# A change to a kernel

A Trainium2 kernel in Tile for eight cores. Each change is traced through the code before it is run; then its result is given, and at the end why.

## The inputs

From the reference program:

~~~python
kernel_name = 'mk_seq_preln_d1_jaxref_r4_c894bc'
~~~

The reference program's inputs, by name, type and shape, before any split over the cores:

~~~text
L0_attn_x: bfloat16 [4, 2048, 256]
L0_attn_wq: bfloat16 [256, 256]
L0_attn_bq: bfloat16 [256]
L0_attn_wk: bfloat16 [256, 256]
L0_attn_bk: bfloat16 [256]
L0_attn_wv: bfloat16 [256, 256]
L0_attn_bv: bfloat16 [256]
L0_attn_wo: bfloat16 [256, 256]
L0_attn_bo: bfloat16 [256]
L0_ffn_Wg: bfloat16 [8, 256, 256]
L0_ffn_Wu: bfloat16 [8, 256, 256]
L0_ffn_Wd: bfloat16 [8, 256, 256]
L0_ffn_Wr: bfloat16 [256, 8]
L0_ffn_temperature: bfloat16 [1]
~~~

## The kernel

This version passes the check below.

~~~python
from concourse import bass, mybir
F32 = mybir.dt.float32
BF16 = mybir.dt.bfloat16
I32 = mybir.dt.int32
ALU = mybir.AluOpType
ACTF = mybir.ActivationFunctionType
ENG = mybir.EngineType
GOLDEN_CENTER = 0.36787944117144233
GOLDEN_LOWER = 0.5 - 0.28768207245178085
GOLDEN_UPPER = 0.5
def input_shard_spec():
    return {"L0_attn_x": (("core_a", "core_b"), None, None)}
MANUAL = {ENG.PE, ENG.DVE, ENG.Activation, ENG.Pool}
class Kern:
    CHUNKS = ((0, 256), (256, 256), (512, 256), (768, 128), (896, 128))
    SAFE = (1e-30, 1e25)
    WARM = 10
    KEEP = 1100
    SPILL = 5
    ROOM = 2
    LAG = 2
    def __init__(self, tc, ins, outs):
        self.tc, self.nc = tc, tc.nc
        self.ins, self.out = ins, outs[0]
        self.qa, self.qb, self.due = [], [], []
        self.cols, self.room = 0, 0
        self.post_exp, self.shifted = [], False
        self.late, self.tiny, self.qd, self.scalers, self.downs = [], [], [], [], 0
    def setup(self):
        nc, tc, ins = self.nc, self.tc, self.ins
        cp = self.const
        x = ins["L0_attn_x"]
        g = nc.gpsimd
        self.pid = nc.partition_id()
        self.par = self.pid % 2
        def load(name, shape, src, eng=None):
            t = cp.tile(shape, BF16, name=name)
            (eng or nc.sync).dma_start(out=t[:], in_=src)
            return t
        w2 = lambda n: ins["L0_attn_" + n][:, :].rearrange("(k p) n -> p k n", p=128)
        row = lambda n: ins["L0_attn_" + n][:].rearrange("(o n) -> o n", o=1)
        xin = lambda c: x[0, 512 * c:512 * (c + 1), :].rearrange("(j p) d -> p j d", p=128)
        xs0 = cp.tile([128, 4, 256], BF16, name="x0")
        for h, e in ((0, nc.sync), (1, nc.scalar)):
            e.dma_start(out=xs0[:, 2 * h:2 * h + 2, :], in_=xin(0)[:, 2 * h:2 * h + 2, :])
        self.x_sb = [xs0]
        self.wraw, self.brow = {}, {}
        self.wraw["wk"] = load("wk", [128, 2, 256], w2("wk"), nc.scalar)
        self.wraw["wq"] = load("wq", [128, 2, 256], w2("wq"), nc.sync)
        self.brow["bk"] = load("bk", [1, 256], row("bk"))
        self.brow["bq"] = load("bq", [1, 256], row("bq"))
        self.wraw["wv"] = load("wv", [128, 2, 256], w2("wv"), nc.sync)
        self.brow["bv"] = load("bv", [1, 256], row("bv"))
        for c in (1, 2, 3):
            self.x_sb.append(load(f"x{c}", [128, 4, 256], xin(c)))
        self.bob = load("bob", [128, 256], ins["L0_attn_bo"][:].partition_broadcast(128))
        self.tb = load("tb", [128, 1], ins["L0_ffn_temperature"][:].partition_broadcast(128))
        self.xo = cp.tile([128, 8, 256], BF16, name="xo")
        for i in range(8):
            nc.sync.dma_start(out=self.xo[:, i, :], in_=x[0, bass.ds(self.par + 256 * i, 128, step=2), :])
        self.wo = load("wo", [128, 2, 256], w2("wo"))
        self.wr = load("wr", [128, 2, 8], ins["L0_ffn_Wr"][:, :].rearrange("(k p) n -> p k n", p=128))
        self.wg = cp.tile([128, 8, 2, 256], BF16, name="wg")
        self.wu = cp.tile([128, 8, 2, 256], BF16, name="wu")
        self.wd = cp.tile([128, 8, 2, 256], BF16, name="wd")
        for e2 in range(4):
            for t, n in ((self.wg, "Wg"), (self.wu, "Wu"), (self.wd, "Wd")):
                nc.sync.dma_start(out=t[:, 2 * e2:2 * e2 + 2, :, :],
                                  in_=ins["L0_ffn_" + n][2 * e2:2 * e2 + 2, :, :].rearrange("e (k p) n -> p e k n", p=128))
        self.ident = cp.tile([128, 128], BF16, name="ident")
        g.memset(self.ident[:], 1.0)
        g.affine_select(out=self.ident[:], in_=self.ident[:], compare_op=ALU.is_equal, fill=0.0,
                        base=0, pattern=[[-1, 128]], channel_multiplier=1)
        self.good = cp.tile([128, 16], F32, name="good")
        nc.vector.memset(self.good[:], 1.0)
        self.ones = cp.tile([128, 1], BF16, name="ones")
        nc.vector.memset(self.ones[:], 1.0)
        self.mhalf = cp.tile([128, 4], F32, name="mhalf")
        g.memset(self.mhalf[:], -0.5)
        self.onerow = cp.tile([1, 128], BF16, name="onerow")
        nc.vector.memset(self.onerow[:], 1.0)
        one = cp.tile([1, 1], BF16, name="one")
        nc.vector.memset(one[:], 1.0)
        z = self.zero = cp.tile([128, 512], BF16, name="zero")
        nc.vector.memset(z[:].bitcast(I32), 0)
        w = self.psd.tile([128, 2, 256], F32, name="pd")
        for _ in range(self.WARM):
            self.mm(w[:].rearrange("p a b -> p (a b)"), self.ident[:], z[:], True, True)
        act = cp.tile([1, 1], F32, name="act")
        nc.scalar.activation(out=act[:], in_=one[:], func=ACTF.Exp)
        pt = self.ps.tile([128, 512], F32, name="pbias", tag="gu")
        for m, n in enumerate(("bk", "bq")):
            for q in range(2):
                nc.tensor.matmul(pt[:, 2 * m + q:2 * m + q + 1], self.brow[n][:, 128 * q:128 * (q + 1)], one[:], start=True, stop=True)
        bs = cp.tile([128, 4], F32, name="bs")
        nc.scalar.copy(bs[:], pt[:, 0:4])
        self.bias = {"bk": bs[:, 0:2], "bq": bs[:, 2:4]}
        ip = cp.tile([128, 1], I32, name="ip")
        g.iota(ip[:], pattern=[[0, 1]], base=0, channel_multiplier=1)
        nc.vector.tensor_scalar(out=ip[:], in0=ip[:], scalar1=16, scalar2=None, op0=ALU.bitwise_and)
        self.half = cp.tile([128, 2], F32, name="half")
        nc.vector.tensor_copy(self.half[:, 0:1], ip[:])
        nc.vector.tensor_scalar(out=self.half[:, 1:2], in0=self.half[:, 0:1], scalar1=8.0, scalar2=None, op0=ALU.is_ge)
        nc.vector.tensor_scalar(out=self.half[:, 0:1], in0=self.half[:, 0:1], scalar1=8.0, scalar2=None, op0=ALU.is_lt)
    def init_v(self, c):
        self.nc.gpsimd.memset(self.V[c][:].bitcast(I32)[:, :, :, 8:16], 0x3F803F80)
    def setup_mask(self):
        nc, cp = self.nc, self.const
        g = nc.gpsimd
        it = cp.tile([128, 64], I32, name="it")
        g.iota(it[:], pattern=[[2, 64]], base=0, channel_multiplier=-1)
        two = cp.tile([128, 2], F32, name="two")
        g.memset(two[:, 0:1], 0.0)
        g.memset(two[:, 1:2], 1.0)
        parf = cp.tile([128, 1], F32, name="parf")
        g.tensor_copy(parf[:], two[:, bass.ds(nc.gpsimd.partition_id() % 2, 1)])
        itf = cp.tile([128, 64], F32, name="itf")
        g.tensor_copy(itf[:], it[:])
        self.mask = cp.tile([128, 1, 1, 64], BF16, name="mask")
        g.tensor_scalar(out=self.mask[:, 0, 0, :], in0=itf[:], scalar1=parf[:, 0:1], scalar2=0.0, op0=ALU.add, op1=ALU.is_ge)
    def check(self, rc):
        v, good = self.nc.vector, self.good
        self.tiny.append(lambda: v.scalar_tensor_tensor(out=good[:], in0=rc, scalar=self.SAFE[0], in1=good[:], op0=ALU.is_ge, op1=ALU.mult))
        self.tiny.append(lambda: v.scalar_tensor_tensor(out=good[:], in0=rc, scalar=self.SAFE[1], in1=good[:], op0=ALU.is_le, op1=ALU.mult))
    def fold_bias(self):
        nc, cp = self.nc, self.const
        pb = self.ps.tile([128, 2, 128], F32, name="pb", tag="gu")
        for k in range(2):
            self.mm(pb[:, k, :], self.brow["bv"][:, 128 * k:128 * (k + 1)], self.onerow[:], True, True)
        bv = cp.tile([128, 2, 128], BF16, name="bvc")
        nc.vector.tensor_copy(bv[:], pb[:])
        po = self.ps.tile([128, 256], F32, name="po", tag="gu")
        for k in range(2):
            self.mm(po[:], bv[:, k, :], self.wo[:, k, :], k == 0, k == 1)
        self.bob2 = cp.tile([128, 256], F32, name="bob2")
        nc.vector.tensor_tensor(out=self.bob2[:], in0=po[:], in1=self.bob[:], op=ALU.add)
    def bias_xo(self, i):
        self.nc.gpsimd.tensor_add(self.xo[:, i, :], self.xo[:, i, :], self.bob2[:])
    def setup3(self):
        nc, cp = self.nc, self.const
        tf = cp.tile([128, 1], F32, name="tf")
        tb = self.tb
        nc.vector.tensor_copy(tf[:], tb[:])
        self.tinv = cp.tile([128, 1], F32, name="tinv")
        nc.vector.reciprocal(self.tinv[:], tf[:])
        nc.vector.tensor_scalar(out=self.tinv[:], in0=self.tinv[:], scalar1=0.5, scalar2=None, op0=ALU.mult)
    def ln_stats(self, src, n, name):
        nc, wp = self.nc, self.small
        st = wp.tile([128, n, 6], F32, name=name + "st")
        mv = wp.tile([128, n, 2], F32, name=name + "mv")
        for j in range(n):
            nc.vector.bn_stats(out=st[:, j, :], in_=src(j))
        for j in range(n):
            nc.vector.bn_aggr(out=mv[:, j, :], in_=st[:, j, :])
        v = wp.tile([128, n], F32, name=name + "v")
        nc.gpsimd.tensor_scalar(out=v[:], in0=mv[:, :, 1], scalar1=1.0, scalar2=1e-5, op0=ALU.mult, op1=ALU.add)
        r = wp.tile([128, n], F32, name=name + "r")
        nc.gpsimd.tensor_tensor(out=r[:], in0=v[:], in1=self.mhalf[:, 0:n], op=ALU.pow)
        return mv, r
    def mm(self, out, lhsT, rhs, start, stop, **kw):
        m = lhsT.shape[-1]
        w = m if self.tail else 32
        for r in range(0, m, w):
            self.nc.tensor.matmul(out[r:r + w], lhsT[:, r:r + w], rhs, start=start, stop=stop, **kw)
        self.cols += rhs.free_size()
    def tr(self, out, in_):
        m = in_.shape[-1]
        w = m if self.tail else 32
        for r in range(0, m, w):
            self.nc.tensor.transpose(out[r:r + w], in_[:, r:r + w], self.ident[:])
        self.cols += 128
    def ln_apply(self, src, dst, mv, r, n):
        for j in range(n):
            self.nc.vector.tensor_scalar(out=dst[:, j, :], in0=src(j), scalar1=mv[:, j, 0:1], scalar2=r[:, j:j + 1],
                                         op0=ALU.subtract, op1=ALU.mult)
    def proj0(self):
        nc = self.nc
        x = self.x_sb[0]
        xn = self.work.tile([128, 4, 256], BF16, name="xn")
        st = [self.ln_stats(lambda j: x[:, 2 * h + j, :], 2, "l1") for h in range(2)]
        pts = [self.ps.tile([128, 2, 256], BF16, name="ptr", tag="gu") for h in range(2)]
        for h in range(2):
            mv, r = st[h]
            self.ln_apply(lambda j: x[:, 2 * h + j, :], xn[:, 2 * h:2 * h + 2], mv, r, 2)
            for t in range(2):
                for k in range(2):
                    self.tr(pts[h][:, k, 128 * t:128 * (t + 1)], xn[:, 2 * h + t, 128 * k:128 * (k + 1)])
        self.xn_tiles(0)
        nc.scalar.copy(self.xnT[0][:, :, 0:256], pts[0][:])
        nc.vector.tensor_copy(self.xnT[0][:, :, 256:512], pts[1][:])
        nc.vector.tensor_copy(self.xnTo[0][:], self.xnT[0][:, :, bass.ds(self.par, 256, step=2)])
        self.k_piece(0, 0)()
        self.q_piece(0, 0)()
    @staticmethod
    def head(g, r):
        return 8 * (g // 2) + 2 * r + g % 2
    def k_piece(self, c, m):
        nc = self.nc
        def f():
            pk = self.ps.tile([128, 512], F32, name="pk", tag="gu")
            for k in range(2):
                self.mm(pk, self.wraw["wk"][:, k, 128 * m:128 * (m + 1)], self.xnT[c][:, k, :], k == 0, k == 1)
            if c < 2:
                nc.scalar.activation(out=self.KT[m][c][:], in_=pk[:], func=ACTF.Identity, bias=self.bias["bk"][:, m:m + 1], scale=1.0)
            else:
                nc.vector.tensor_scalar(out=self.KT[m][c][:], in0=pk[:], scalar1=self.bias["bk"][:, m:m + 1], scalar2=None, op0=ALU.add)
        return f
    def q_piece(self, c, m):
        nc = self.nc
        def f():
            pq = self.ps.tile([128, 256], F32, name="pq", tag="gu")
            for k in range(2):
                self.mm(pq, self.wraw["wq"][:, k, 128 * m:128 * (m + 1)], self.xnTo[c][:, k, :], k == 0, k == 1)
            for e in range(2):
                nc.vector.tensor_scalar(out=self.QT[2 * m + e][c][:], in0=pq[:], scalar1=self.bias["bq"][:, m:m + 1],
                                        scalar2=self.half[:, e:e + 1], op0=ALU.add, op1=ALU.mult)
        return f
    def xn_tiles(self, c):
        self.xnT[c] = self.xtp.tile([128, 2, 512], BF16, name="xnT")
        self.xnTo[c] = self.xtp.tile([128, 2, 256], BF16, name="xnTo")
    def v_pieces(self, c):
        nc = self.nc
        def p_v(h):
            def f():
                pv = self.ps.tile([128, 2, 256], F32, name="pv", tag="gu")
                for jj in range(2):
                    j = 2 * h + jj
                    for k in range(2):
                        self.mm(pv[:, jj, :], self.xnT[c][:, k, 128 * j:128 * (j + 1)], self.wraw["wv"][:, k, :], k == 0, k == 1)
                (nc.scalar.copy if c < 2 else nc.vector.tensor_copy)(self.V[c][:, 2 * h:2 * h + 2, :, 0:16], pv[:].rearrange("p j (h i) -> p j h i", i=16))
            return f
        return [p_v(0), p_v(1)]
    def ln_pieces(self, c):
        x = self.x_sb[c]
        st = {}
        def p_st():
            st["mv"], st["r"] = self.ln_stats(lambda j: x[:, j, :], 4, "l1")
        def p_ln():
            self.xn[c] = self.work.tile([128, 4, 256], BF16, name="xn")
            self.ln_apply(lambda j: x[:, j, :], self.xn[c], st["mv"], st["r"], 4)
        return p_st, p_ln
    def tr_piece(self, c):
        nc = self.nc
        def f():
            xn = self.xn[c]
            self.xn_tiles(c)
            pt = self.ps.tile([128, 2, 512], BF16, name="ptr", tag="gu")
            for j in range(4):
                for k in range(2):
                    self.tr(pt[:, k, 128 * j:128 * (j + 1)], xn[:, j, 128 * k:128 * (k + 1)])
            nc.vector.tensor_copy(self.xnT[c][:], pt[:])
            nc.vector.tensor_copy(self.xnTo[c][:], self.xnT[c][:, :, bass.ds(self.par, 256, step=2)])
        return f
    def pairs(self, c):
        q0, n = self.CHUNKS[c]
        d = q0 // 64
        full = lambda js, col: [(j, 0, n, col + n * i) for i, j in enumerate(js)]
        if n == 256:
            res = [([(d + 3, 192, 64, 0), (d, 0, 256, 64)], 320, ((0, 2),)),
                   ([(d + 1, 64, 64, 0), (d + 2, 128, 128, 64), (d + 1, 128, 128, 192)], 320, ((0, 2),))]
            res[0] = (res[0][0][::-1],) + res[0][1:]
            rest = [(j, j + 1) for j in range(0, d, 2)]
        else:
            x = 2 if d % 4 == 2 else 1
            js = list(range(d))
            tail, js = js[d - x:], js[:d - x]
            res = [([(d, 0, 128, 64), (d + 1, 64, 64, 0)] + full(tail, 192), 192 + n * x, ((0, 2),))]
            rest, m = [], -(-len(js) // 4)
            for i in range(m):
                k = -(-len(js) // (m - i))
                rest.append(js[:k])
                js = js[k:]
        rest = [(full(js, 0), n * len(js), ()) for js in rest]
        return rest + res if c < len(self.CHUNKS) - 1 else res + rest
    def later(self, n, f, g=0):
        self.due.append([n, f, g])
    def run_due(self):
        now, wait = [], []
        for d in self.due:
            d[0] -= 1
            if d[0] <= 0 and (d[2] <= self.room or self.tail):
                self.room -= d[2]
                now.append(d[1])
            else:
                wait.append(d)
        self.due = wait
        for f in now:
            f()
    def attn(self):
        nc = self.nc
        self.tail = False
        seq = []
        for c, (q0, nq) in enumerate(self.CHUNKS):
            for g in range(4):
                ps = self.pairs(c)
                done = 0
                tot = sum(len(p[0]) for p in ps)
                for n, (blks, w, masks) in enumerate(ps):
                    seq.append(dict(c=c, g=g, blks=blks, w=w, masks=masks, first=done, tot=tot, last=(n == len(ps) - 1), start=(n == 0), P={}))
                    done += len(blks)
        N = len(seq)
        left = {c: sum(1 for s in seq if s["c"] == c) for c in range(len(self.CHUNKS))}
        O = None
        self.Osb = {}
        credit = 0.0
        c0 = -1
        self.qk(seq[0], 0)()
        for n in range(N + self.LAG):
            if n < N:
                self.qk(seq[n], 1)()
                if n == 0 and not self.shifted:
                    for f in self.v_pieces(0):
                        f()
            self.pop_tiny(2)
            ex = self.qk(seq[n + 1], 0) if n + 1 < N else None
            self.cols, self.room = 0, self.ROOM
            if n < N:
                c = seq[n]["c"]
                rem = left[c]
                if c != c0:
                    c0 = c
                    self.start_chunk(c, n)
                todo = len(self.qa) + self.downs
                credit = min(3.0, credit + todo / (rem + (self.SPILL if n + rem < N else 0))) if todo else 0.0
                held = sum(d[2] for d in self.due if d[0] <= 1) + sum(g for m, f, g in self.qb if m <= n)
                if self.qa and credit >= 1 and self.qa[0][0] and held < self.room:
                    self.qa.pop(0)[1]()
                    credit -= 1
                    self.room -= 1
            if ex:
                ex()
            while self.post_exp:
                self.post_exp.pop(0)()
            if n >= self.LAG:
                a = seq[n - self.LAG]
                if a["start"]:
                    O = self.pso.tile([128, 512], F32, name="O")
                self.av(a, O)
                if a["last"]:
                    nq = self.CHUNKS[a["c"]][1]
                    ob = self.osb.tile([128, 256], BF16, name="Osb")
                    nc.vector.tensor_copy(ob[:, 0:nq], O[:, 0:nq])
                    self.Osb[a["g"]] = ob
                    if a["g"] == 3:
                        self.post(a["c"], dict(self.Osb))
            self.pop_tiny(2)
            if n < N:
                self.run_due()
                while self.qb and self.qb[0][0] <= n:
                    m, f, g = self.qb.pop(0)
                    self.room -= g
                    f()
                    self.pop_tiny(1)
                while credit >= 1:
                    if self.qa and not self.qa[0][0] and self.room > 0:
                        self.qa.pop(0)[1]()
                        self.room -= 1
                    elif self.qd:
                        self.qd.pop(0)()
                        self.downs -= 1
                    else:
                        break
                    credit -= 1
                self.run_scale()
                left[c] -= 1
                if self.LAG <= n < N - 2 and not a["last"]:
                    while self.cols < self.KEEP * seq[n]["w"] / 512:
                        self.mm(O[:, 256:512], self.ident[:], self.zero[:, 0:256], False, False, skip_group_check=True)
            self.flush_late()
        self.tail, self.fin, self.fill = True, None, 768
        while not self.fin or self.downs:
            self.cols = 0
            self.run_due()
            if self.qa:
                self.qa.pop(0)[1]()
            if self.qd:
                self.qd.pop(0)()
                self.downs -= 1
            self.run_scale()
            self.flush_late()
            if not self.fin:
                self.pop_tiny(99)
                while self.cols < self.fill:
                    self.mm(O[:, 256:512], self.ident[:], self.zero[:, 0:256], False, False, skip_group_check=True)
        self.fin()
        while self.due:
            self.run_due()
    def run_scale(self):
        if self.scalers and self.scalers[0]():
            self.scalers.pop(0)
    def pop_tiny(self, k):
        for _ in range(k):
            if self.tiny:
                self.tiny.pop(0)()
    def flush_late(self):
        while self.late:
            self.late.pop(0)()
            self.pop_tiny(1)
    def start_chunk(self, c, n):
        if self.shifted or c > 3:
            return
        K, Q = self.k_piece, self.q_piece
        when = ((None, None, None, 0, 1, 0, 2, 3, 5), (0, 1, 2, 4, 5, 6, 8, 11, 13), (0, 1, 2, 5, 7, 8, 10, 16, 19), (0, 0, 1, 4, 5))[c]
        todo = [K(c, 0)] + self.v_pieces(c) + [K(c, 1), Q(c, 1)]
        if c < 3:
            todo += list(self.ln_pieces(c + 1)) + [self.tr_piece(c + 1), Q(c + 1, 0)]
        self.qb += sorted([(n + w, f, int(i not in (5, 6))) for i, (w, f) in enumerate(zip(when, todo)) if w is not None], key=lambda t: t[0])
        if c == 0:
            self.qb.append((n + 6, self.fold_bias, 2))
    def qk(self, s, u):
        nc = self.nc
        g, w = s["g"], s["w"]
        q0, nq = self.CHUNKS[s["c"]]
        qt, qs = q0 // 256, q0 % 256
        S = self.pss.tile([128, 2, 512], F32, name="S")
        P = self.pp.tile([128, 2, 512], BF16, name="P")
        for (j, qo, k, col) in s["blks"]:
            for b in range(2):
                r = 2 * u + b
                nc.tensor.matmul(S[:, b, col:col + k], self.KT[g // 2][j // 4][32 * r:32 * r + 32, 128 * (j % 4):128 * (j % 4 + 1)],
                                 self.QT[g][qt][32 * r:32 * r + 32, qs + qo:qs + qo + k], start=True, stop=not self.shifted)
                if self.shifted:
                    nc.tensor.matmul(S[:, b, col:col + k], self.ko[32 * r:32 * r + 32, :],
                                     self.QM[g][qt][32 * r:32 * r + 32, qs + qo:qs + qo + k], start=False, stop=True)
        s["P"][u] = P
        def ex():
            nc.scalar.activation(out=P[:, :, 0:w], in_=S[:, :, 0:w], func=ACTF.Exp, scale=0.25)
            for col, m in s["masks"]:
                v = P[:, :, col:col + 64 * m].rearrange("p b (m t) -> p b m t", t=64)
                (nc.vector if s["c"] == 0 and u else nc.gpsimd).tensor_mul(v, v, self.mask[:].to_broadcast([128, 2, m, 64]))
        return ex
    def av(self, s, O):
        nc = self.nc
        g = s["g"]
        nq = self.CHUNKS[s["c"]][1]
        for i, (j, qo, k, col) in enumerate(s["blks"]):
            for r in range(4):
                nc.tensor.matmul(O[32 * r:32 * r + 32, qo:qo + k], self.V[j // 4][:, j % 4, self.head(g, r), :], s["P"][r // 2][:, r % 2, col:col + k],
                                 start=(s["first"] + i == 0), stop=(s["first"] + i == s["tot"] - 1))
    def post(self, c, Osb):
        nc = self.nc
        q0, nq = self.CHUNKS[c]
        T = nq // 128
        st = {}
        def p1():
            if not self.shifted:
                for t in range(T):
                    self.bias_xo(q0 // 128 + t)
            pt = self.ps.tile([128, 2, 16, 32], BF16, name="pot", tag="gu")
            for t in range(T):
                for g in range(4):
                    self.tr(pt[:, t, 8 * (g // 2):8 * (g // 2) + 8, :].rearrange("p (r e) i -> p r e i", e=2)[:, :, g % 2, :], Osb[g][:, 128 * t:128 * (t + 1)])
            rc = self.small.tile([128, 2, 16, 1], F32, name="rc")
            nc.vector.reciprocal(rc[:, 0:T], pt[:, 0:T, :, 16:17])
            if not self.shifted:
                for t in range(T):
                    self.check(rc[:, t, :, 0])
            on = self.work.tile([128, 2, 16, 16], BF16, name="on")
            for t in range(T):
                nc.vector.tensor_tensor(out=on[:, t], in0=pt[:, t, :, 0:16], in1=rc[:, t].to_broadcast([128, 16, 16]), op=ALU.mult)
            st["on"] = on
            self.later(1, p2, 1)
        def p2():
            pt = self.ps.tile([128, 2, 256], BF16, name="pat", tag="gu")
            on = st["on"][:].rearrange("p t h i -> p t (h i)")
            for k in range(2):
                for t in range(T):
                    self.tr(pt[:, k, 128 * t:128 * (t + 1)], on[:, t, 128 * k:128 * (k + 1)])
            at = self.work.tile([128, 2, 256], BF16, name="at")
            nc.vector.tensor_copy(at[:, :, 0:nq], pt[:, :, 0:nq])
            st["at"] = at
            self.later(1, p3, 1)
        def p3():
            px = self.ps.tile([128, 2, 256], F32, name="px", tag="gu")
            at = st["at"]
            for t in range(T):
                for k in range(2):
                    self.mm(px[:, t, :], at[:, k, 128 * t:128 * (t + 1)], self.wo[:, k, :], k == 0, k == 1)
            x1 = self.x1p.tile([128, 2, 256], F32, name="x1")
            i0 = q0 // 128
            nc.vector.tensor_tensor(out=x1[:, 0:T], in0=px[:, 0:T], in1=self.xo[:, i0:i0 + T, :], op=ALU.add)
            st["x1"] = x1
            st["mv"], st["r"] = self.ln_stats(lambda t: x1[:, t, :], T, "l2")
            if self.tail:
                self.fill = 1536
                warm = self.small.tile([1, 1], BF16, name="warm")
                nc.scalar.activation(out=warm[:], in_=self.ones[0:1, :], func=ACTF.Silu)
            self.later(1, p3b)
        def p3b():
            x1 = st["x1"]
            xn = self.work.tile([128, 2, 256], BF16, name="xn2")
            self.ln_apply(lambda t: x1[:, t, :], xn, st["mv"], st["r"], T)
            st["xn"] = xn
            self.later(1, p4, 1)
        def p4():
            pt = self.ps.tile([128, 2, 256], BF16, name="pxt", tag="gu")
            for k in range(2):
                for t in range(T):
                    self.tr(pt[:, k, 128 * t:128 * (t + 1)], st["xn"][:, t, 128 * k:128 * (k + 1)])
            xt = self.x1p.tile([128, 2, 256], BF16, name="xt2")
            nc.vector.tensor_copy(xt[:, :, 0:nq], pt[:, :, 0:nq])
            st["xt"] = xt
            if c == len(self.CHUNKS) - 1 and not self.shifted:
                self.send_flags()
            self.later(1, p5, 1)
        def p5():
            pl = self.ps.tile([128, 2, 8], F32, name="pl", tag="gu")
            for t in range(T):
                for k in range(2):
                    self.mm(pl[:, t, :], st["xt"][:, k, 128 * t:128 * (t + 1)], self.wr[:, k, :], k == 0, k == 1)
            if c == len(self.CHUNKS) - 1:
                self.route(pl, T, st, None)
                self.fin = lambda: self.last_ffn(c, st)
            else:
                self.route(pl, T, st, lambda: self.later(1, p6, 1))
                self.ffn_pieces(c, st)
        def p6():
            pw = self.ps.tile([16, 128], BF16, name="pw", tag="gu")
            nc.tensor.transpose(pw[0:8 * T], st["W"][:, :, 0:T].rearrange("p e t -> p (e t)"), self.ident[:])
            wt = self.work.tile([16, 128], BF16, name="wt")
            nc.vector.tensor_copy(wt[0:8 * T], pw[0:8 * T])
            dr = self.dram.tile([16, 128], BF16, name=f"wdr{c}")
            nc.sync.dma_start(out=dr[0:8 * T], in_=wt[0:8 * T])
            wb = self.wbp.tile([128, 8, 256], BF16, name="wb")
            nc.sync.dma_start(out=wb[:, :, 0:nq], in_=dr[0:8 * T].rearrange("a q -> (a q)").partition_broadcast(128).rearrange("p (e q) -> p e q", e=8))
            st["wb"] = wb
            self.later(3, lambda: st.update(ready=True))
        self.later(1, p1, 1)
    def route(self, pl, N, st, done):
        nc, sp = self.nc, self.small
        v = nc.vector
        T = lambda n, k=8: sp.tile([128, N, k], F32, name=f"{n}{N}")
        th, z, d, ds, w, fb, m8, rp, fw, u = (T(n) for n in ("th", "zone", "d", "dist", "rw", "fb", "m8", "rep", "fw", "u"))
        ws, no, rs = (T(n, 1) for n in ("ws", "no", "rs"))
        last = done is None
        W = st["W"] = sp.tile([128, 8, N], F32 if last else BF16, name=f"W{N}{last}")
        nc.scalar.activation(out=th[:], in_=pl[:, 0:N, :], func=ACTF.Tanh, scale=self.tinv[:, 0:1])
        q = self.tiny.append
        def exps_by_tanh():
            t2, a, b = (sp.tile([128, 2, N, 8], F32, name=n) for n in ("tt", "ta", "tb"))
            nc.scalar.activation(out=t2[:, 0], in_=ds[:], func=ACTF.Tanh, scale=-5.0)
            nc.scalar.activation(out=t2[:, 1], in_=ds[:], func=ACTF.Tanh, scale=-0.5 / 0.3)
            q(lambda: v.tensor_scalar(out=a[:], in0=t2[:], scalar1=-1.0, scalar2=1.0, op0=ALU.mult, op1=ALU.add))
            q(lambda: v.reciprocal(a[:], a[:]))
            q(lambda: v.scalar_tensor_tensor(out=b[:], in0=t2[:], scalar=1.0, in1=a[:], op0=ALU.add, op1=ALU.mult))
            return b[:, 0], b[:, 1]
        def exps():
            nc.scalar.activation(out=w[:], in_=ds[:], func=ACTF.Exp, scale=-10.0)
            nc.scalar.activation(out=fb[:], in_=ds[:], func=ACTF.Exp, scale=-1.0 / 0.3)
        def start():
            q(lambda: v.tensor_scalar(out=d[:], in0=th[:], scalar1=0.5, scalar2=0.5 - GOLDEN_CENTER, op0=ALU.mult, op1=ALU.add))
            q(lambda: v.scalar_tensor_tensor(out=ds[:], in0=d[:], scalar=-1.0, in1=d[:], op0=ALU.mult, op1=ALU.max))
            q(lambda: v.tensor_scalar(out=z[:], in0=th[:], scalar1=2 * GOLDEN_LOWER - 1, scalar2=None, op0=ALU.is_ge))
            q(lambda: v.scalar_tensor_tensor(out=z[:], in0=th[:], scalar=2 * GOLDEN_UPPER - 1, in1=z[:], op0=ALU.is_le, op1=ALU.mult))
            if self.tail:
                def go():
                    rest(*exps_by_tanh())
                q(go)
            else:
                q(lambda: self.later(1, lambda: (exps(), self.later(1, rest))))
        def rest(w0=w[:], fb=fb):
            q(lambda: v.tensor_mul(w[:], w0, z[:]))
            for t in range(N):
                q(lambda t=t: v.max(out=m8[:, t, :], in_=fb[:, t, :]))
            q(lambda: v.tensor_reduce(out=ws[:], in_=w[:], axis=mybir.AxisListType.X, op=ALU.add))
            q(lambda: v.memset(m8[:, :, 2:8], 2.0))
            q(lambda: v.tensor_scalar(out=no[:], in0=ws[:], scalar1=1e-8, scalar2=None, op0=ALU.is_lt))
            for t in range(N):
                q(lambda t=t: v.match_replace(out=rp[:, t, :], in_to_replace=m8[:, t, :], in_values=fb[:, t, :], imm_value=0.0))
            q(lambda: v.tensor_sub(fw[:], fb[:], rp[:]))
            for t in range(N):
                q(lambda t=t: v.scalar_tensor_tensor(out=u[:, t, :], in0=fw[:, t, :], scalar=no[:, t, :], in1=w[:, t, :], op0=ALU.mult, op1=ALU.add))
            q(lambda: v.tensor_reduce(out=rs[:], in_=u[:], axis=mybir.AxisListType.X, op=ALU.add))
            q(lambda: v.tensor_scalar(out=rs[:], in0=rs[:], scalar1=1e-8, scalar2=None, op0=ALU.max))
            q(lambda: v.reciprocal(rs[:], rs[:]))
            for t in range(N):
                q(lambda t=t: v.tensor_scalar(out=W[:, :, t], in0=u[:, t, :], scalar1=rs[:, t, :], scalar2=1.0 if last else 0.5, op0=ALU.mult, op1=ALU.mult))
            if done:
                q(done)
        if self.tail:
            start()
        else:
            self.later(1, start)
    def ffn_pieces(self, c, st):
        nc = self.nc
        q0, nq = self.CHUNKS[c]
        T = nq // 128
        ne = 256 // nq
        U = 8 // ne
        H, A, HW = {}, {}, {}
        D = {}
        def mm(ps, w, u):
            for e in range(ne):
                for i in range(2):
                    for k in range(2):
                        self.mm(ps[:, e, i, :], w[:, ne * u + e, k, 128 * i:128 * (i + 1)], st["xt"][:, k, 0:nq], k == 0, k == 1)
        shape = [128, ne, 2, nq]
        def ps(name):
            if self.tail:
                t = self.pss.tile([128, 2, 512], F32, name="S")
                return t[:, 0, :].rearrange("p (e i q) -> p e i q", e=ne, i=2)
            return self.ps.tile(shape, F32, name=name, tag="gu")[:]
        def gate(u):
            def f():
                pg = ps("pg")
                mm(pg, self.wg, u)
                t = self.work.tile(shape, BF16, name="tanh", tag="tanh")
                tanh = lambda: nc.scalar.activation(out=t[:], in_=pg, func=ACTF.Tanh, scale=0.5)
                if self.tail:
                    tanh()
                else:
                    self.post_exp.append(tanh)
                def fin():
                    a = self.work.tile(shape, BF16, name="sil", tag="sil")
                    nc.vector.scalar_tensor_tensor(out=a[:], in0=t[:], scalar=1.0, in1=pg, op0=ALU.add, op1=ALU.mult)
                    A[u] = a
                self.late.append(fin)
            return f
        def up(u):
            def f():
                pu = ps("pu")
                mm(pu, self.wu, u)
                def fin():
                    h = self.hp.tile(shape, BF16, name="h", tag="h")
                    nc.vector.tensor_tensor(out=h[:], in0=pu, in1=A.pop(u)[:], op=ALU.mult)
                    H[u] = h
                self.late.append(fin)
            return f
        def scale(u):
            hw = self.hp.tile(shape, BF16, name="hw", tag="hw")
            w = st["wb"][:, ne * u:ne * (u + 1), 0:nq].rearrange("p e (o q) -> p e o q", o=1).to_broadcast(shape)
            (nc.vector if self.tail else nc.gpsimd).tensor_tensor(out=hw[:], in0=H[u][:], in1=w, op=ALU.mult)
            HW[u] = hw
        def down(u):
            def f():
                if u == 0:
                    D["d"] = self.psd.tile([128, 2, 256], F32, name="pd")
                d = D["d"]
                n = 0
                for e in range(ne):
                    for t in range(T):
                        for i in range(2):
                            self.mm(d[:, t, :], HW[u][:, e, i, 128 * t:128 * (t + 1)], self.wd[:, ne * u + e, i, :],
                                    u == 0 and n == 0, u == U - 1 and e == ne - 1 and i == 1, skip_group_check=True)
                            n += 1
                if u == U - 1:
                    def fin():
                        y = self.work.tile([128, 256 * T], BF16, name=f"y{T}")
                        nc.vector.tensor_tensor(out=y[:].rearrange("p (t d) -> p t d", t=T), in0=d[:, 0:T], in1=st["x1"][:, 0:T], op=ALU.add)
                        self.later(1, lambda: self.send(c, y))
                    if self.tail:
                        self.later(1, fin)
                    else:
                        fin()
            return f
        def next_scale():
            u = D.setdefault("u", 0)
            if u < U and st.get("ready") and u in H:
                scale(u)
                D["u"] += 1
                self.qd.append(down(u))
            return D["u"] == U
        for u in range(U):
            self.qa.append((True, gate(u)))
            self.qa.append((False, up(u)))
        self.scalers.append(next_scale)
        self.downs += U
    def last_ffn(self, c, st):
        nc = self.nc
        q0, nq = self.CHUNKS[c]
        assert nq == 128
        shape = [128, 2, 2, 128]
        d = [self.pss.tile([128, 2, 512], F32, name="S") for _ in range(2)]
        H, late = {}, {}
        def gu(u):
            p = []
            for w in (self.wg, self.wu):
                t = [self.ps, self.ps, self.psd, self.pso][2 * (u % 2) + len(p)].tile(shape, F32, name="pg", tag=("gu", "gu", "pd", "O")[2 * (u % 2) + len(p)])
                for e in range(2):
                    for i in range(2):
                        for k in range(2):
                            self.mm(t[:, e, i, :], w[:, 2 * u + e, k, 128 * i:128 * (i + 1)], st["xt"][:, k, 0:128], k == 0, k == 1)
                p.append(t)
            a = self.work.tile(shape, BF16, name="sil", tag="sil")
            nc.scalar.activation(out=a[:], in_=p[0][:], func=ACTF.Silu)
            h = H[u] = self.hp.tile(shape, BF16, name="h", tag="h")
            nc.vector.tensor_tensor(out=h[:], in0=p[1][:], in1=a[:], op=ALU.mult)
            self.pop_tiny(8)
        def slot(e):
            if e < 4:
                return d[e // 2][:, 0, 256 * (e % 2):256 * (e % 2) + 256]
            if e not in late:
                pool, tag = ((self.psd, "pd"), (self.ps, "gu"), (self.ps, "gu"), (self.pso, "O"))[e - 4]
                late[e] = pool.tile([128, 2, 256], F32, name="dl", tag=tag)
            return late[e][:, 0, :]
        def dn(u):
            for e in range(2):
                o = slot(2 * u + e)
                for i in range(2):
                    self.mm(o, H[u][:, e, i, :], self.wd[:, 2 * u + e, i, :], i == 0, i == 1)
        self.pop_tiny(7)
        for u in range(4):
            if u == 2 and not self.shifted:
                count = self.count_flags(d[1][0:1, 1, 0:1])
            gu(u)
            if u == 3 and not self.shifted:
                count()
            if u >= 2:
                dn(u - 2)
        self.pop_tiny(99)
        y = self.work.tile([128, 256], BF16, name="y1")
        acc = d[0][:, 1, 0:256]
        wf = st["W"]
        x1 = st["x1"][:, 0, :]
        Z = {}
        def z(*es):
            for e in es:
                Z[e] = self.hp.tile([128, 256], BF16, name="z", tag="hw")
                nc.scalar.activation(out=Z[e][:], in_=slot(e), func=ACTF.Copy, scale=wf[:, e, 0:1])
        def add(*es):
            for e in es:
                self.mm(acc, self.ident[:], Z[e][:], e == 0, e == 6)
        z(0, 1, 2, 3)
        dn(2)
        dn(3)
        z(4, 6)
        add(0, 1, 2, 3, 4, 6)
        for e in (5, 7):
            v = self.x1p.tile([128, 256], F32, name="xa")
            nc.vector.scalar_tensor_tensor(out=v[:], in0=slot(e), scalar=wf[:, e, 0:1], in1=x1, op0=ALU.mult, op1=ALU.add)
            x1 = v[:]
        nc.vector.tensor_tensor(out=y[:], in0=acc, in1=x1, op=ALU.add)
        if not self.shifted:
            self.bad = nc.values_load(self.badt[0:1, 0:1], min_val=0, max_val=1)
        self.send(c, y)
    def send_flags(self):
        nc, tc = self.nc, self.tc
        gm = self.small.tile([128, 1], F32, name="gm")
        nc.vector.tensor_reduce(out=gm[:], in_=self.good[:], axis=mybir.AxisListType.X, op=ALU.min)
        y = self.small.tile([128, 2], BF16, name="fl")
        nc.vector.tensor_copy(y[:], gm[:].to_broadcast([128, 2]))
        rv = self.flags = self.const.tile([128, 8, 2], BF16, name="rvf")
        with tc.collective(replica_groups=[list(range(8))], shared_outs=[rv[:]], sems=1) as cc:
            (sem,) = cc.sems
            inc = cc.remote_dma_broadcast_einops(rv[:], y[:], remote_sem=sem, repeat="R p f -> S p R f")
            cc.wait_inc(sem, inc, acquire=[rv[:]])
    def send(self, c, y):
        nc, tc = self.nc, self.tc
        q0, nq = self.CHUNKS[c]
        T = nq // 128
        w = 256 * T
        rv = self.rvp.tile([128, 8, w], BF16, name=f"rv{w}")
        with tc.collective(replica_groups=[list(range(8))], shared_outs=[rv[:]], sems=1) as cc:
            (sem,) = cc.sems
            inc = cc.remote_dma_broadcast_einops(rv[:], y[:], remote_sem=sem, repeat="R p f -> S p R f")
            cc.wait_inc(sem, inc, acquire=[rv[:]])
        o = self.out[:, 2 * q0:2 * (q0 + nq), :].rearrange("b (t p two) d -> b p t two d", two=2, p=128)
        r = rv[:].rearrange("p (b two) (t d) -> b p t two d", two=2, d=256)
        if c == len(self.CHUNKS) - 1:
            o = self.out[:, 2 * q0:2 * (q0 + nq), :].rearrange("b (p two) d -> p b (two d)", two=2)
            r = rv[:].rearrange("p (b two) d -> p b (two d)", two=2)
            for b, eng in ((0, nc.sync), (2, nc.scalar)):
                eng.dma_start(out=o[:, b:b + 2], in_=r[:, b:b + 2])
            return
        for b in range(4):
            for t in range(T):
                nc.sync.dma_start(out=o[b, :, t], in_=r[b, :, t])
    def count_flags(self, p):
        nc = self.nc
        f = self.small.tile([128, 1], BF16, name="ff")
        nc.vector.tensor_reduce(out=f[:], in_=self.flags[:], axis=mybir.AxisListType.XY, op=ALU.min)
        self.badt = self.const.tile([1, 1], I32, name="bad")
        def count():
            nc.tensor.matmul(p, f[:], self.ones[:], start=True, stop=True)
            self.tiny.append(lambda: nc.vector.tensor_scalar(out=self.badt[:], in0=p, scalar1=127.5, scalar2=None, op0=ALU.is_lt))
        return count
    def rerun(self):
        nc = self.nc
        v = nc.vector
        self.shifted = True
        self.ko = self.fb.tile([128, 128], BF16, name="ko")
        v.memset(self.ko[:], 0.0)
        for r in range(4):
            v.memset(self.ko[32 * r:32 * r + 1, :], 1.0)
        self.QM = [[self.fb.tile([128, 256], BF16, name=f"QM{g}_{c}") for c in range(4)] for g in range(4)]
        for g in range(4):
            for c in range(4):
                v.memset(self.QM[g][c][:], 0.0)
        par = self.fb.tile([128, 1], F32, name="parv")
        two = self.fb.tile([128, 2], F32, name="twov")
        v.memset(two[:, 0:1], 0.0)
        v.memset(two[:, 1:2], 1.0)
        v.tensor_copy(par[:], two[:, bass.ds(nc.vector.partition_id() % 2, 1)])
        neg = self.fb.tile([128, 2, 512], BF16, name="neg")
        for i in range(2):
            it = self.fb.tile([128, 512], I32, name="itv")
            nc.gpsimd.iota(it[:], pattern=[[1, 512]], base=-256 * i, channel_multiplier=-2)
            fl = self.fb.tile([128, 512], F32, name="flv")
            v.tensor_copy(fl[:], it[:])
            v.tensor_scalar(out=fl[:], in0=fl[:], scalar1=par[:, 0:1], scalar2=0.5, op0=ALU.subtract, op1=ALU.is_ge)
            v.tensor_scalar(out=neg[:, i, :], in0=fl[:], scalar1=-1e30, scalar2=None, op0=ALU.mult)
        for i in range(8):
            mx = self.work.tile([128, 16, 4], F32, name="mx")
            for h in range(16):
                g, r = h // 4, h % 4
                for c in range(i // 2 + 1):
                    S = self.pss.tile([128, 2, 512], F32, name="S")
                    nc.tensor.matmul(S[:, 0, :], self.QT[g][i // 2][32 * r:32 * r + 32, 128 * (i % 2):128 * (i % 2) + 128],
                                     self.KT[g // 2][c][32 * r:32 * r + 32, :], start=True, stop=True)
                    src = S[:, 0, :]
                    if c == i // 2:
                        t = self.fb.tile([128, 512], F32, name="flv")
                        v.tensor_tensor(out=t[:], in0=src, in1=neg[:, i % 2, :], op=ALU.add)
                        src = t[:]
                    v.tensor_reduce(out=mx[:, h, c:c + 1], in_=src, axis=mybir.AxisListType.X, op=ALU.max)
            m = self.work.tile([128, 16], F32, name="m")
            v.tensor_reduce(out=m[:], in_=mx[:, :, 0:i // 2 + 1], axis=mybir.AxisListType.X, op=ALU.max)
            nm = self.work.tile([128, 16], BF16, name="nm")
            v.tensor_scalar(out=nm[:], in0=m[:], scalar1=-1.0, scalar2=None, op0=ALU.mult)
            pt = self.ps.tile([128, 1024], BF16, name="pnm", tag="gu")
            nc.tensor.transpose(pt[0:16, 0:128], nm[:], self.ident[:])
            nt = self.nmt[i] = self.const.tile([16, 128], BF16, name=f"nmT{i}")
            v.tensor_copy(nt[:], pt[0:16, 0:128])
        for h in range(16):
            g, r = h // 4, h % 4
            for i in range(8):
                nc.sync.dma_start(out=self.QM[g][i // 2][32 * r:32 * r + 1, 128 * (i % 2):128 * (i % 2) + 128], in_=self.nmt[i][h:h + 1, :])
        self.attn()
    def run(self):
        tc = self.tc
        with (
            tc.sbuf_pool(name="const", bufs=1) as self.const,
            tc.sbuf_pool(name="work", bufs=2) as self.work,
            tc.sbuf_pool(name="small", bufs=2) as self.small,
            tc.sbuf_pool(name="x1p", bufs=3) as self.x1p,
            tc.sbuf_pool(name="wbp", bufs=2) as self.wbp,
            tc.sbuf_pool(name="rvp", bufs=2) as self.rvp,
            tc.sbuf_pool(name="xtp", bufs=2) as self.xtp,
            tc.sbuf_pool(name="fb", bufs=1) as self.fb,
            tc.sbuf_pool(name="hp", bufs=9) as self.hp,
            tc.sbuf_pool(name="osb", bufs=8) as self.osb,
            tc.sbuf_pool(name="pp", bufs=8) as self.pp,
            tc.tile_pool(name="dram", bufs=1, space=bass.MemoryType.DRAM) as self.dram,
            tc.psum_pool(name="ps", bufs=2) as self.ps,
            tc.psum_pool(name="psd", bufs=1) as self.psd,
            tc.psum_pool(name="pso", bufs=1) as self.pso,
            tc.psum_pool(name="pss", bufs=2) as self.pss,
        ):
            with tc.manual_schedule(engines=MANUAL):
                cp = self.const
                self.xnTo, self.xnT = {}, {}
                self.KT = [[cp.tile([128, 512], BF16, name=f"KT{g}_{c}") for c in range(4)] for g in range(2)]
                self.QT = [[cp.tile([128, 256], BF16, name=f"QT{g}_{c}") for c in range(4)] for g in range(4)]
                self.V = [cp.tile([128, 4, 16, 32], BF16, name=f"V{c}") for c in range(4)]
                self.tail = True
                self.setup()
                self.proj0()
                self.xn = {}
                self.init_v(0)
                self.setup_mask()
                for c in (1, 2, 3):
                    self.init_v(c)
                self.setup3()
                self.attn()
                with tc.If(self.bad > 0):
                    self.nmt = {}
                    self.rerun()
def kernel(tc, ins, outs):
    Kern(tc, ins, outs).run()
~~~

## The check

Each version is built for the chip and then run in the instruction-level simulator with its race detector on. The run must end, and the outputs must be finite and agree with the reference within bounds. A version can fail by a data race, a semaphore race, a deadlock, NaN or inf, wrong values, a read of memory that it has not written, or a refusal by the build. The simulator fills memory that was never written with NaN and refuses most reads of bytes that still belong to an earlier tile. Tile gives a tile its slot at its first write; tiles of one tag take their slots in the order in which the code first writes them, while other ready work may be reordered; a deadlock over slots is found when the kernel is built.

## Change 1, to the kernel above

~~~diff
--- before.py
+++ after.py
@@ -17,7 +17,7 @@
     WARM = 10
     KEEP = 1100
     SPILL = 5
-    ROOM = 2
+    ROOM = 3
     LAG = 2
     def __init__(self, tc, ins, outs):
         self.tc, self.nc = tc, tc.nc
@@ -320,13 +320,13 @@
                 if c != c0:
                     c0 = c
                     self.start_chunk(c, n)
-                todo = len(self.qa) + self.downs
+                todo = len(self.qa) + 0.5 * self.downs
                 credit = min(3.0, credit + todo / (rem + (self.SPILL if n + rem < N else 0))) if todo else 0.0
                 held = sum(d[2] for d in self.due if d[0] <= 1) + sum(g for m, f, g in self.qb if m <= n)
-                if self.qa and credit >= 1 and self.qa[0][0] and held < self.room:
-                    self.qa.pop(0)[1]()
+                if self.qa and credit >= 1 and held <= self.room - 2:
+                    self.qa.pop(0)()
                     credit -= 1
-                    self.room -= 1
+                    self.room -= 2
             if ex:
                 ex()
             while self.post_exp:
@@ -351,16 +351,10 @@
                     self.room -= g
                     f()
                     self.pop_tiny(1)
-                while credit >= 1:
-                    if self.qa and not self.qa[0][0] and self.room > 0:
-                        self.qa.pop(0)[1]()
-                        self.room -= 1
-                    elif self.qd:
-                        self.qd.pop(0)()
-                        self.downs -= 1
-                    else:
-                        break
-                    credit -= 1
+                while self.qd and credit >= 0.5 and self.cols < 1100:
+                    self.qd.pop(0)()
+                    self.downs -= 1
+                    credit -= 0.5
                 self.run_scale()
                 left[c] -= 1
                 if self.LAG <= n < N - 2 and not a["last"]:
@@ -368,11 +362,11 @@
                         self.mm(O[:, 256:512], self.ident[:], self.zero[:, 0:256], False, False, skip_group_check=True)
             self.flush_late()
         self.tail, self.fin, self.fill = True, None, 768
-        while not self.fin or self.downs:
+        while not self.fin or self.downs or self.due:
             self.cols = 0
             self.run_due()
             if self.qa:
-                self.qa.pop(0)[1]()
+                self.qa.pop(0)()
             if self.qd:
                 self.qd.pop(0)()
                 self.downs -= 1
@@ -383,8 +377,6 @@
                 while self.cols < self.fill:
                     self.mm(O[:, 256:512], self.ident[:], self.zero[:, 0:256], False, False, skip_group_check=True)
         self.fin()
-        while self.due:
-            self.run_due()
     def run_scale(self):
         if self.scalers and self.scalers[0]():
             self.scalers.pop(0)
@@ -485,13 +477,13 @@
                 self.fill = 1536
                 warm = self.small.tile([1, 1], BF16, name="warm")
                 nc.scalar.activation(out=warm[:], in_=self.ones[0:1, :], func=ACTF.Silu)
-            self.later(1, p3b)
+            self.later(1 + (c < len(self.CHUNKS) - 1), p3b)
         def p3b():
             x1 = st["x1"]
             xn = self.work.tile([128, 2, 256], BF16, name="xn2")
             self.ln_apply(lambda t: x1[:, t, :], xn, st["mv"], st["r"], T)
             st["xn"] = xn
-            self.later(1, p4, 1)
+            self.later(1 + (c < len(self.CHUNKS) - 1), p4, 1)
         def p4():
             pt = self.ps.tile([128, 2, 256], BF16, name="pxt", tag="gu")
             for k in range(2):
@@ -587,7 +579,7 @@
         T = nq // 128
         ne = 256 // nq
         U = 8 // ne
-        H, A, HW = {}, {}, {}
+        H, HW = {}, {}
         D = {}
         def mm(ps, w, u):
             for e in range(ne):
@@ -600,32 +592,26 @@
                 t = self.pss.tile([128, 2, 512], F32, name="S")
                 return t[:, 0, :].rearrange("p (e i q) -> p e i q", e=ne, i=2)
             return self.ps.tile(shape, F32, name=name, tag="gu")[:]
-        def gate(u):
-            def f():
-                pg = ps("pg")
-                mm(pg, self.wg, u)
-                t = self.work.tile(shape, BF16, name="tanh", tag="tanh")
-                tanh = lambda: nc.scalar.activation(out=t[:], in_=pg, func=ACTF.Tanh, scale=0.5)
-                if self.tail:
-                    tanh()
-                else:
-                    self.post_exp.append(tanh)
-                def fin():
-                    a = self.work.tile(shape, BF16, name="sil", tag="sil")
-                    nc.vector.scalar_tensor_tensor(out=a[:], in0=t[:], scalar=1.0, in1=pg, op0=ALU.add, op1=ALU.mult)
-                    A[u] = a
-                self.late.append(fin)
-            return f
-        def up(u):
-            def f():
-                pu = ps("pu")
-                mm(pu, self.wu, u)
-                def fin():
-                    h = self.hp.tile(shape, BF16, name="h", tag="h")
-                    nc.vector.tensor_tensor(out=h[:], in0=pu, in1=A.pop(u)[:], op=ALU.mult)
-                    H[u] = h
-                self.late.append(fin)
-            return f
+        def unit(u):
+            pu = ps("pu")
+            mm(pu, self.wu, u)
+            up = self.work.tile(shape, BF16, name="up", tag="up")
+            nc.vector.tensor_copy(up[:], pu)
+            pg = ps("pg")
+            mm(pg, self.wg, u)
+            t = self.work.tile(shape, BF16, name="tanh", tag="tanh")
+            tanh = lambda: nc.scalar.activation(out=t[:], in_=pg, func=ACTF.Tanh, scale=0.5)
+            if self.tail:
+                tanh()
+            else:
+                self.post_exp.append(tanh)
+            a = self.work.tile(shape, BF16, name="gu", tag="sil")
+            nc.vector.tensor_tensor(out=a[:], in0=pg, in1=up[:], op=ALU.mult)
+            def fin():
+                h = self.hp.tile(shape, BF16, name="h", tag="h")
+                nc.vector.scalar_tensor_tensor(out=h[:], in0=t[:], scalar=1.0, in1=a[:], op0=ALU.add, op1=ALU.mult)
+                H[u] = h
+            self.late.append(fin)
         def scale(u):
             hw = self.hp.tile(shape, BF16, name="hw", tag="hw")
             w = st["wb"][:, ne * u:ne * (u + 1), 0:nq].rearrange("p e (o q) -> p e o q", o=1).to_broadcast(shape)
@@ -661,8 +647,7 @@
                 self.qd.append(down(u))
             return D["u"] == U
         for u in range(U):
-            self.qa.append((True, gate(u)))
-            self.qa.append((False, up(u)))
+            self.qa.append(lambda u=u: unit(u))
         self.scalers.append(next_scale)
         self.downs += U
     def last_ffn(self, c, st):
~~~

### Trace

1. The diff in order.
 - `ROOM = 3`: the per-step counter for tag "gu" (two PSUM slots).
 - `todo` weighs downs by 0.5; the gate pop becomes one call costing 2 of room, allowed when `held <= self.room - 2`.
 - Downs: `while self.qd and credit >= 0.5 and self.cols < 1100`.
 - Tail: the loop also runs while `self.due`; the drain after `self.fin()` goes.
 - The delays before `p3b` and before `p4` each grow by one step except in the last chunk.
 - `gate`/`up` become `unit(u)`: tags "gu" twice, new work tag "up", "tanh", "sil", hp tag "h".
 - `qa` now holds plain callables.

2. Are there leftovers of the tuple form? The uses are `self.qa.pop(0)()` in the step and in the tail, `len(self.qa)`, and the append `lambda u=u: unit(u)`. None indexes an element, and `u=u` binds each index. `A` had only the removed closures as users.

3. Does `unit` compute the same value? Before: a=(t+1)·pg, h=pu·a. Now: up=pu, a=pg·up, h=(t+1)·a. The product is the same, and the 0.5 in `W` for non-last chunks stays. The extra bf16 rounding of `up` is of the size of those already present. Each DVE instruction reads at most one PSUM tensor, `pu` or `pg`, and writes bf16 to SBUF. The PSUM page's limit of one PSUM input and its 4-byte write rule are kept.

4. Is every operand written first? `up` is copied from `pu` before `a`; `t` is written by `tanh`, popped from `post_exp` after `ex()` in the same step; `fin` reads `t` in `flush_late` at the step's end. For n = N-1, `ex` is None but the `post_exp` loop still runs. For n ≥ N no unit starts. In the tail `tanh()` is immediate. No read precedes its write.

5. Can "gu" deadlock with two slots? In a step PE issues unit's pu and pg. pu is released by the DVE copy, emitted at once. pg is released by `a` and by `tanh`; between pg and `tanh` only `ex()` is emitted, which needs no gu tile. The ACT order is exp(n,1), exp(n+1,0), tanh, and the exp's scores were issued by PE before the unit. The next gu tile comes from `run_due` or `qb`, with both readers already emitted. Room may go negative through `qb`, but it is only a counter. No backward edge exists.

6. ACT and DVE both read pg. Can that be a bank collision? Tile's tracker serializes two engines on one bank within a tensor, and `a` and `tanh` name the same tile, so the pair is ordered.

7. Can tag "h" (9 slots) or "hw" (9) block? Chunk 0 enters `ffn_pieces` at step t. Its route takes start at t+1, about 21 tiny items at roughly four a step, p6 near t+9, ready near t+12. At most 8 units exist by then, so 8 h. Chunk 1 has pairs d=4: 4 per g, 16 steps, so its units start about t+16, when four or so scales are out; after that one unit and one scale a step keep h near 5 until chunk 0's scales are out, and chunk 1's own 8 units can then bring it to at most 8. Next gaps: chunk 2 has 24 steps, chunk 3 has 16.
 For hw: a unit step adds 8·256 = 2048 columns, so no down runs there. A scale still adds one hw per step, up to 8 for one chunk. New scales need a new ready, about 12 steps after p5, of which at most 8 are unit steps; the others take up to two downs each (1024 columns each, the test before each). The credit stays fed because `todo` includes downs. Nine slots are not exceeded on this count.

8. Tail. Does the loop end? Chunk 3's post comes at i3+2 of N-1 = i3+16; p1 +0, p2 +1, p3 +2, p3b +4, p4 +6, p5 +7, start +8, exps about +10, rest about +11, so `done` may fall into the tail. Last chunk: p1, p2, p3, p3b, p4, p5 take iterations 1 to 6, each of the first five calling `pop_tiny(99)`. Chunk 3's `done` therefore fires before `fin` is set, even if `start` runs there through `exps_by_tanh`. p6 and `later(3, ...)` follow in `run_due`, then at most four scales and downs. `due` empties after `fin` and `send`, since the tail ignores room.

9. Removed drain: does something remain in `due` after `self.fin()`? `last_ffn` calls `self.send(c, y)` directly and adds nothing to `due`. Its tiny items go with `pop_tiny(99)`. Chunk 3's output add is now emitted before `last_ffn` takes "pd", and both "S" slots are free of unit readers before `d` claims them. Every core traces the same order of collectives.

10. Later p3b and p4: do the three x1 and xt2 slots hold? Chunk 3's x1 needs chunk 0's output add, and chunk 4's needs chunk 1's; a whole chunk lies between. Wb's two slots: chunk 2's load needs chunk 0's scales, done by then.

11. SBUF space, growth 2·1024 for "up". Bytes per partition, tiny tiles padded to 32: const 82080, work 20672, small 4096, x1p 12288, wbp 8192, rvp 24576, xtp 6144, fb 14656, hp 18432, osb 4096, pp 16384. The sum is 211616. The SBUF page gives about 208 KiB usable. The rest is about 1,200 bytes: it fits, narrowly, and an uncounted reservation would matter. PSUM: 2 gu + 1 + 1 + 2·2 = 8 banks, unchanged.

12. Rerun: at the end of the first `attn`, `downs` is 0, so `qa` and `qd` are empty, and `due` is empty by the loop condition. The second pass starts clean.

13. Weighing: no step reached a fault. The riskiest access is pg read by both `a` and the postponed `tanh` while "gu" has two slots, closed by `post_exp` running before any later gu allocation. The space margin and the estimated h/hw counts are the remaining doubt. The forecast is a pass.

Verdict before the run: it passes the check (chance of passing: 80 in 100).

### Result

The version passed the check.

## Why change 1 passed

A near version deadlocked:

~~~text
concourse.bass_interp.DeadlockException: Deadlock detected!
Tile pg_5979 (needed by I-5980, InstMatmult from kernel.py::164) is waiting for a slot of tag 'pd' of pool 'psd' (bufs=1); all of that tag's slots are held by pd_5876.
If the tiles on a line above must be live at the same time, raise bufs= for their tag or give some of them another tag.
Core 0, ins I-5981, InstMatmult from kernel.py::164 deadlocked waiting for instruction I-5980, InstMatmult from kernel.py::164 to start in instruction I-5981
Core 0, ins I-5982, InstMatmult from kernel.py::164 deadlocked waiting for instruction I-5981, InstMatmult from kernel.py::164 to start in instruction I-5982
[cut]
~~~

From that version to this one:

~~~diff
--- before.py
+++ after.py
@@ -363,5 +363,5 @@
             self.flush_late()
         self.tail, self.fin, self.fill = True, None, 768
-        while not self.fin or self.downs:
+        while not self.fin or self.downs or self.due:
             self.cols = 0
             self.run_due()
@@ -378,6 +378,4 @@
                     self.mm(O[:, 256:512], self.ident[:], self.zero[:, 0:256], False, False, skip_group_check=True)
         self.fin()
-        while self.due:
-            self.run_due()
     def run_scale(self):
         if self.scalers and self.scalers[0]():
~~~

The easiest place to break is the tail's handover of tag `pd`, a pool with one slot. `down` fills the chunk's `pd`. On the last unit in the tail, its only reader, the output add in `fin`, is put off by `self.later(1, fin)`. `last_ffn` then takes `pd` again for a `pg` tile in `gu(1)`.

In the near version the loop ended on `while not self.fin or self.downs`. Once `self.fin` was set, the last down brought `downs` to zero and the loop left with `fin` still in `due`. `self.fin()` wrote the new tile first, and the add came only in the later `while self.due`. The message says this: `pg_5979` waits for a slot of `pd`, held by `pd_5876`. That `pd_5876` is chunk 3's sum is likely; the message gives only the tile.

`or self.due` drains the add before `self.fin()`. `last_ffn` itself puts nothing in `due`, so dropping the later drain loses nothing. That first writes of one tag go in code order is in the stated check, and that `pd_5876` still held the slot is in the message; Tile's release of a tile depends on all its accessors.

The kernel before change 1 also passes and has the near version's two loops. There chunk 3 is likely finished before p5 sets `fin`, since p3b and p4 run earlier; no run shows its timing.

On a chip. No chip run of this version is shown, and a pass in the simulator leaves that open.

The trace in hindsight. Step 9 decided it: the output add comes before `last_ffn` takes "pd". Step 8 supplies the loop's end but not the timing: with p6 in the first tail iteration, ready comes in the fourth, scales in the fourth to seventh and downs in the fifth to eighth, while p5 sets `fin` in the sixth.

Step 5 is false in "between pg and `tanh` only `ex()` is emitted": `unit` also emits `nc.vector.tensor_tensor(out=a[:], in0=pg, ...)` there; the conclusion holds.

Step 11's total of 211616 bytes recounts correctly, and about 1,200 are left. The pass settles the space doubt and that the `h` and `hw` slots cause no deadlock; step 7 reached the latter by estimate.

To carry over. When work is put off through a queue and the loop that drains it ends on other counters, check that the last postponed reader of a one-slot tag is emitted before the next writer of that tag.
